# A change to a kernel

A Trainium2 kernel in raw Bass. Each change is traced through the code before it is run; then its result is given, and at the end why.

## The inputs

From the reference program:

~~~python
kernel_name = 'mk_gps_d1_gnn_r8_17e58e'
~~~

The reference program's inputs, by name, type and shape:

~~~text
x: float32 [1250, 512]
src: int32 [21250]
dst: int32 [21250]
edge_weight: float32 [21250]
L0_gnn_Wm: float32 [512, 256]
L0_gnn_bm: float32 [256]
L0_gnn_W1: float32 [512, 128]
L0_gnn_b1: float32 [128]
L0_gnn_gamma: float32 [128]
L0_gnn_beta: float32 [128]
L0_gnn_W2: float32 [128, 512]
L0_gnn_b2: float32 [512]
L0_mix_Wq: float32 [512, 512]
L0_mix_bq: float32 [512]
L0_mix_Wk: float32 [512, 512]
L0_mix_bk: float32 [512]
L0_mix_Wv: float32 [512, 512]
L0_mix_bv: float32 [512]
L0_mix_Wp: float32 [512, 512]
L0_mix_bp: float32 [512]
L0_ffn_Ws: float32 [512, 8]
L0_ffn_bs: float32 [8]
L0_ffn_W1: float32 [8, 512, 256]
L0_ffn_b1: float32 [8, 256]
L0_ffn_W2: float32 [8, 256, 512]
L0_ffn_b2: float32 [8, 512]
~~~

## The kernel

This version passes the check below. Parts that the changes do not touch are left out, as marked.

~~~python
from contextlib import ExitStack
import numpy as np
import concourse.bass as bass
import concourse.mybir as mybir
F32 = mybir.dt.float32
I32 = mybir.dt.int32
F16 = mybir.dt.float16
F32R = mybir.dt.float32r
ALU = mybir.AluOpType
ACT = mybir.ActivationFunctionType
X = mybir.AxisListType.X
N, D, NE = 1250, 512, 21250
TP, NT = 125, 10
KD = D // 128
H, DH = 8, 64
MD, GH = D // 2, D // 4
E, F = 8, 256
KF = F // 128
EC = NE // TP
CH = 128
NC = (N + E * (CH - 1)) // CH
RING = 8
PADID = 2000
W_ROW = D + 4
R_P, R_RS, R_NM = D, D + 1, D + 2
LN_EPS = 1e-5
WIN = 250
NW = N // WIN
AW = WIN + 1
NB = NT * NW
GC = 10
NG = EC // GC
# ... lines 33 to 38 stand in the diff
WB0, WBANKS, IDLE_IN, IDLE_OUT = 2, 4, 6, 7
TRASH, SPARE = NB * AW, 4
HALF = 112
RUN_UP = 12
CONSTS, CW = {}, 0
for _n, _w in (("ident", 128), ("ones", 128), ("cols", WIN), ("buck", NB), ("chunks", 2), ("trash", 1),
               ("tag", NT), ("prefer", NT * E), ("chunk", NC * E), ("eps", 1)):
    CONSTS[_n] = (CW, _w)
    CW += _w
HALVES, HW = {}, 0
for _n, _w in (("ones", TP), ("before", TP), ("strip", 2 * (NG + 1)), ("upto", NG)):
    HALVES[_n] = (HW, _w)
    HW += _w
BIAS, BW = {}, 0
for _n, _w in (("q", D), ("k", D), ("p", D), ("g2", D), ("s", E), ("m", MD)):
    BIAS[_n] = (BW, _w)
    BW += _w
# ... lines 56 to 68 left out
def build(nc, x, edge_src, edge_dst, edge_w, consts, halves, biases, small, fold, wqkv, wp, bvt, w1f, w2f, b2f, out):
    with ExitStack() as ctx:
        def sb(name, shape, dt=F32):
            return ctx.enter_context(nc.sbuf_tensor(name, shape, dt))
        def sem(name):
            return ctx.enter_context(nc.semaphore(name))
        slots = nc.dram_tensor("slots", [SLOTS, RW], F32).ap()
# ... lines 76 to 84 left out
        def const(name):
            a, w = CONSTS[name]
            return cst[:, a:a + w]
# ... lines 88 to 90 left out
        def bias(name):
# ... lines 92 to 96 left out
        ident, ones = const("ident"), const("ones")
        ones_row, zero_col = half("ones")[0:1, :], half("before")[0:1, 0:1]
        base = (nc.sbuf_usable_end - 4 * REGION) // 32 * 32
        def place(name, col, shape, dt=F32):
            return nc.alloc_sbuf_tensor_at(name, shape, dt, offset=base + 4 * col)
        w_raw = place("w_raw", 0, [128, KD, WN])
        w_hi = place("w_hi", 6144, [128, KD, WP], F32R)
        w_lo = place("w_lo", 13312, [128, KD, WP], F32R)
        q_sb = place("q_sb", 20480, [TP, NT, D])
        k_sb = place("k_sb", 25600, [TP, 2, D])
        v_sb = place("v_sb", 26624, [TP, 2, KD, 129])
        xT_hi = place("xT_hi", 27656, [128, 2, KD, TP], F32R)
        xT_lo = place("xT_lo", 28656, [128, 2, KD, TP], F32R)
        msg = place("msg", 29656, [TP, NT, MD])
        fld = place("fld", 29656, [128, FW])
        wp_raw = place("wp_raw", 32216, [128, KD, D])
        wp_hi = place("wp_hi", 34264, [128, KD, D], F32R)
        wp_lo = place("wp_lo", 36312, [128, KD, D], F32R)
        qT = place("qT", 0, [128, KD, N])
        ao = k_sb
        E0 = 34264
        hot = place("hot", E0, [TP, EC, NB], F16)
        record = place("record", E0 + 4256, [TP, EC, RW])
        src_i = place("src_i", E0 + 4936, [TP, EC], I32)
        dst_i = place("dst_i", E0 + 5112, [TP, EC], I32)
        wraw = place("wraw", E0 + 5288, [TP, EC])
        s_hi = place("s_hi", E0 + 5464, [TP, EC], I32)
        d_hi = place("d_hi", E0 + 5640, [TP, EC], I32)
        bucket = place("bucket", E0 + 5816, [TP, EC])
        slot_i = place("slot_i", E0 + 5992, [TP, EC], I32)
        row_i = place("row_i", E0 + 6168, [TP, EC], I32)
        picked = place("picked", E0 + 6344, [TP, GC, NB])
        of_b = place("of_b", E0 + 6344, [TP, 4, 2, NB])
        zeros = place("zeros", E0 + 6344, [128, 172])
        adj = place("adj", 0, [TP, (NB + SPARE) * AW])
# ... lines 132 to 139 stand in the diff
        upd = place("upd", 27584, [TP, 2, D])
        x2T = place("x2T", 28608, [128, 2, KD, TP])
        w1_sb = [place("w1a", 36568, [128, KD // 2, E * F]), place("w1b", 20480, [128, KD // 2, E * F])]
        w2_hi = place("w2_hi", 0, [128, KF, E * D], F32R)
        w2_raw = place("w2_raw", 8192, [128, KF, E * D])
        w2_lo = place("w2_lo", 8192, [128, KF, E * D], F32R)
        b2_sb = place("b2_sb", 16384, [128, E * D])
        row_hot = place("row_hot", 25136, [TP, NT, CH], F16)
        chunk_tag = place("chunk_tag", 25776, [TP, NT, NC], F16)
        rec_c = rec_all[:, 0:RING * W_ROW].rearrange("p (r n) -> p r n", r=RING)
        h_sb = place("h_sb", 25864, [128, 2, F])
        hT = place("hT", 26376, [128, 2, KF, CH])
        hT_hi = place("hT_hi", 26888, [128, 2, KF, CH], F32R)
        hT_lo = place("hT_lo", 27400, [128, 2, KF, CH], F32R)
        chunk_hot = place("chunk_hot", 24576, [TP, NT, NC])
        own = place("own", 24752, [1, NC, E])
        logit = place("logit", 24888, [TP, NT, E])
        eq = place("eq", 24968, [TP, NT, E])
        oh = place("oh", 25048, [TP, NT, E])
        xs = place("xs", 29656, [128, 2, D])
        xsT = place("xsT", 30680, [128, 2, KD, CH])
        y_sb = place("y_sb", 31704, [128, 2, D])
        o_sb = place("o_sb", 32728, [128, 2, D])
        top = sb("top", [TP, 4])
        stat = sb("stat", [TP, NT, 6])
        mv = sb("mv", [TP, NT, 2])
        std = sb("std", [TP, NT])
        rstd = sb("rstd", [TP, NT])
        factors = sb("factors", [TP, NT, 4])
        hmax = sb("hmax", [TP, 2, H])
        hsum = sb("hsum", [TP, 2, H])
        hrec = sb("hrec", [TP, 2, H])
        ctxd = sb("ctxd", [128, 4, 130])
        rden = sb("rden", [TP, 2, 2, 2])
# ... lines 174 to 179 stand in the diff
        at_i = sb("at_i", [8, 128], I32)
        rs = sb("rs", [TP, NT])
        rse = sb("rse", [TP, NT])
        rinv = sb("rinv", [TP, NT])
        valid = sb("valid", [TP, NT])
        oh16 = sb("oh16", [TP, NT, E], F16)
        best = sb("best", [TP, NT])
        lmax = sb("lmax", [TP, NT])
        psm = sb("psm", [TP, NT])
        cnt_i = sb("cnt_i", [TP, 2, E], I32)
        cnt = sb("cnt", [TP, 4, E])
        pos_i = sb("pos_i", [TP, NT], I32)
        ownf = sb("ownf", [1, NC])
        own_i = sb("own_i", [1, NC], I32)
        posf = sb("posf", [TP, 2, NT])
        rc_i = sb("rc_i", [TP, 2, NT], I32)
# ... lines 196 to 198 left out
        banks = ctx.enter_context(nc.psum_tensor("banks", [128, 8, 512], F32))
        bank = [banks[:, i, :] for i in range(8)]
# ... lines 201 to 208 left out
        def hid_at(w):
            return bank[3 + w][:, 0:WIN]
        def upd_at(t):
            return bank[2 + t % 2][0:TP, :]
        def x2_at(t):
            return bank[4 + t % 2]
        def piece(a, i):
            half = E * D // 2
            return a[:, i // 2, i % 2 * half:(i % 2 + 1) * half]
        w1g = fld[:, FOLD["w1g"][0]:FOLD["w1g"][0] + KD * GH].rearrange("p (a k n) -> p a k n", a=2, k=2)
        wmt = fld[:, 0:2 * D].rearrange("p (k n) -> p k n", k=2)
        bm_col = fld[:, FOLD["bm"][0]:FOLD["bm"][0] + 2]
        ld_const, ld_half, ld_edge, ld_w, ld_bias, ld_small, ld_fold = (
            sem("ld_const"), sem("ld_half"), sem("ld_edge"), sem("ld_w"), sem("ld_bias"), sem("ld_small"),
            sem("ld_fold"))
        ld_x = [sem("ld_x0"), sem("ld_x1")]
        ld_wp, ld_w1, ld_b2, ld_bias2 = sem("ld_wp"), sem("ld_w1"), sem("ld_b2"), sem("ld_bias2")
        ld_wk = [sem(f"ld_wk{k}") for k in range(KD)]
        ld_w2k = [sem(f"ld_w2k{i}") for i in range(4)]
        ld_rec = [sem(f"ld_rec{r}") for r in range(RING)]
# ... lines 229 to 236 stand in the diff
        pre_ps, pick_ok, lot_ok = sem("pre_ps"), sem("pick_ok"), sem("lot_ok")
        fold_ps, fold_hi, fold_ok, foldb_ok = sem("fold_ps"), sem("fold_hi"), sem("fold_ok"), sem("foldb_ok")
        w_hi_ok, w_lo_ok, xT_lo_ok, wp_hi_ok, wp_lo_ok, aoT_lo_ok = (
            sem("w_hi_ok"), sem("w_lo_ok"), sem("xT_lo_ok"), sem("wp_hi_ok"), sem("wp_lo_ok"), sem("aoT_lo_ok"))
        stat_ok, var_ok, std_ok, xn_ok, xT_ps, xT_ok = (
            sem("stat_ok"), sem("var_ok"), sem("std_ok"), sem("xn_ok"), sem("xT_ps"), sem("xT_ok"))
        q_ps, k_ps, v_ps, m_ps = sem("q_ps"), sem("k_ps"), sem("v_ps"), sem("m_ps")
        q_got, k_got, v_ok, m_ok = sem("q_got"), sem("k_got"), sem("v_ok"), sem("m_ok")
        shifted, exp_ok, soft_ok, qT_ps, qT_ok, ctx_ps, ctx_ok, ctx_ok1, ctxd_zero = (
            sem("shifted"), sem("exp_ok"), sem("soft_ok"), sem("qT_ps"), sem("qT_ok"), sem("ctx_ps"), sem("ctx_ok"),
            sem("ctx_ok1"), sem("ctxd_zero"))
        row_ps, row_ok, bp_ok = sem("row_ps"), sem("row_ok"), sem("bp_ok")
        num_ps, num_used, ao_ok, aoT_ps, aoT_ok, mix_ps, mix_ok = (
            sem("num_ps"), sem("num_used"), sem("ao_ok"), sem("aoT_ps"), sem("aoT_ok"), sem("mix_ps"), sem("mix_ok"))
        adj_zero, chunk_ok, chunk_ps, win_ok = sem("adj_zero"), sem("chunk_ok"), sem("chunk_ps"), sem("win_ok")
        rinv_ok, even_ok, odd_ok, turn_ps, turn_a, turn_v = (
            sem("rinv_ok"), sem("even_ok"), sem("odd_ok"), sem("turn_ps"), sem("turn_a"), sem("turn_v"))
        hid_ps, hidc_ok, hn_ps, hvar_ok, hstd_ok, hn_ok, hT_ps, hidT_ok, upd_ps, upd_ok, relu_ok, x1_ok = (
            sem("hid_ps"), sem("hidc_ok"), sem("hn_ps"), sem("hvar_ok"), sem("hstd_ok"), sem("hn_ok"), sem("hT_ps"),
            sem("hidT_ok"), sem("upd_ps"), sem("upd_ok"), sem("relu_ok"), sem("x1_ok"))
        var2_ok, std2_ok, x2_ok, x2T_ps, x2T_ok, log_ps, log_ok, lexp_ok, oh_ok, rank_ps = (
            sem("var2_ok"), sem("std2_ok"), sem("x2_ok"), sem("x2T_ps"), sem("x2T_ok"), sem("log_ps"),
            sem("log_ok"), sem("lexp_ok"), sem("oh_ok"), sem("rank_ps"))
        fac_ok, fac_st, tab_ok, ctab_ps, id_ok, exp_of = (
            sem("fac_ok"), sem("fac_st"), sem("tab_ok"), sem("ctab_ps"), sem("id_ok"), sem("exp_of"))
        w2_hi_ok, w2_lo_ok, w2_lo_ok0, hT_hi_ok, hT_lo_ok = (
            sem("w2_hi_ok"), sem("w2_lo_ok"), sem("w2_lo_ok0"), sem("hT_hi_ok"), sem("hT_lo_ok"))
        xs_ok, xsT_ps, xsT_ok, h_ps, h_ok, hc_ps, gelu_ok, y_ps, y_ok, o_ok = (
            sem("xs_ok"), sem("xsT_ps"), sem("xsT_ok"), sem("h_ps"), sem("h_ok"), sem("hc_ps"), sem("gelu_ok"),
            sem("y_ps"), sem("y_ok"), sem("o_ok"))
        v_step = sem("v_step")
# ... lines 268 to 271 left out
        def ctx_copies(copy, h):
            s = slice(64 * h, 64 * h + 64)
            got = bank[7][s, 0:387].rearrange("p (k n) -> p k n", k=3)
            copy(ctxd[s, 0:3, s], got[:, :, s])
            copy(ctxd[s, 0:3, 128 + h], got[:, :, 128])
# ... lines 277 to 280 left out
        def _(sp):
# ... lines 282 to 285 left out
            split(sp, lambda a, b: wraw[a:b], lambda a, b: edges(edge_w)[a:b], ld_w)
            sp.dma_start(cst[:, :], consts).then_inc(ld_const, 16)
            sp.dma_start(hlf[:, :], halves).then_inc(ld_half, 16)
            sp.wait_ge(zeros_set, 1)
            slots_v = slots.rearrange("(p a n) k -> p a (n k)", p=128, a=5)
            sp.dma_start(slots_v, zeros[:, :].unsqueeze(1).to_broadcast([128, 5, 172])).then_inc(slot_zero, 16)
# ... lines 292 to 301 left out
            sp.dma_start(bia[:, BIAS1:BIAS2], biases[BIAS1:BIAS2].partition_broadcast(128)).then_inc(ld_bias2, 16)
            sp.dma_start(sml[:, :], small).then_inc(ld_small, 16)
            sp.wait_ge(mix_ps, NT)
            sp.wait_ge(slot_st, 16 * EC)
            sp.dma_start(got[:, :, :], slots.rearrange("(p c) k -> p c k", p=128)).then_inc(ld_got, 16)
            sp.dma_start(w1_sb[0][:, :, :], w1f[:, 0:KD // 2, :]).then_inc(ld_w1, 16)
            sp.wait_ge(hid_ps, NW)
            for i in range(4):
                sp.dma_start(piece(w2_raw, i), piece(w2f, i)).then_inc(ld_w2k[i], 16)
            sp.dma_start(w1_sb[1][:, :, :], w1f[:, KD // 2:KD, :]).then_inc(ld_w1, 16)
            sp.dma_start(b2_sb[:, :], b2f.partition_broadcast(128)).then_inc(ld_b2, 16)
            for t in range(NT):
                sp.wait_ge(x1_ok, t + 1)
                split(sp, lambda a, b: x1_rows[t * TP + a:t * TP + b, 0:D], lambda a, b: rec[a:b, t, :], x1_st)
            sp.wait_ge(fac_ok, 1)
            sp.dma_start(x1_rows.rearrange("(t p) n -> p t n", p=TP)[:, :, D:W_ROW],
                         factors[:, :, :]).then_inc(fac_st, 16)
# ... lines 319 to 326 stand in the diff
                for c in range(g * GC, (g + 1) * GC):
                    pool.indirect_dma_start(slots, bass.IndirectOffsetOnAxis(ap=row_i[:, c:c + 1], axis=0),
                                            record[:, c, :], None).then_inc(slot_st, 16)
            pool.wait_ge(bp_ok, NT)
            for t in range(NT):
                pool.wait_ge(relu_ok, t + 1)
                pool.tensor_tensor(rec[:, t, :], rec[:, t, :], upd[:, t % 2, :], ALU.add).then_inc(x1_ok, 1)
            pool.wait_ge(w2_hi_ok, 1)
            pool.tensor_tensor(piece(w2_lo, 0), piece(w2_raw, 0), piece(w2_hi, 0), ALU.subtract).then_inc(w2_lo_ok0, 1)
            pool.wait_ge(x1_st, 32 * NT)
            pool.wait_ge(fac_st, 16)
            pool.wait_ge(id_ok, 1)
            def gather(c):
                if c >= RING:
                    pool.wait_ge(o_ok, c - RING + 1)
                pool.indirect_dma_start(rec_c[:, c % RING, :], None, x1_rows,
                                        bass.IndirectOffsetOnAxis(ap=get_i[:, c:c + 1], axis=0)
# ... lines 344 to 346 left out
            for c in range(NC):
                pool.wait_ge(o_ok, c + 1)
                pool.indirect_dma_start(out, bass.IndirectOffsetOnAxis(ap=out_i[:, c:c + 1], axis=0),
# ... lines 350 to 356 left out
        def _(pe):
            pe.wait_ge(ld_const, 16)
            pe.wait_ge(ld_half, 16)
            pe.wait_ge(top_col, 1)
            pe.transpose(bank[3][0:1, 0:TP], top[:, 0:1], ident[0:TP, 0:TP]).then_inc(top_row, 1)
# ... lines 362 to 368 left out
            pe.wait_ge(top_val, 1)
            pe.matmul(bank[4][0:TP, 0:1], ones[0:1, 0:TP], top[0:1, 2:3], start=True, stop=True).then_inc(top_bc, 1)
            pe.wait_ge(count_ok, 1)
            pe.matmul(bank[3][0:TP, 256:256 + NB], half("ones")[0:NG + 1, :], counts[:, :],
                      start=True, stop=True).then_inc(total_ps, 1)
            def prefix(g):
# ... lines 375 to 378 left out
                pe.matmul(p3, half("before")[0:TP, :], hg, start=True, stop=False, skip_group_check=True)
                for s in range(1, GC):
                    pe.matmul(p3[:, s:GC, :], half("ones")[0:TP, :], hg[:, 0:GC - s, :], start=False, stop=False,
                              skip_group_check=True)
                if g == 0:
                    pe.wait_ge(first_ok, 1)
                pe.matmul(p3, half("upto")[0:NG + 1, g:g + 1].to_broadcast([NG + 1, TP]),
                          counts[:, :].unsqueeze(1).to_broadcast([NG + 1, GC, NB]), start=False, stop=True,
                          skip_group_check=True).then_inc(pre_ps, 1)
# ... lines 388 to 390 left out
            for m in range(KD):
                for k in range(2):
                    mm = pe.matmul(bank[(5, 7)[m // 2]][:, m % 2 * MD:(m % 2 + 1) * MD].rearrange("p (a n) -> p a n", a=2),
                                   wmt[:, k, m * 128:(m + 1) * 128], w1g[:, :, k, :],
                                   start=(k == 0 and m % 2 == 0), stop=(k == 1), skip_group_check=True)
            mm.then_inc(fold_ps, 1)
            pe.wait_ge(top_sb, 1)
# ... lines 398 to 443 left out
            def context(t):
# ... lines 445 to 454 left out
                for k in range(KD):
                    kk = k_sb[:, r, k * 128:(k + 1) * 128]
                    first, last = t == 0 and k == 0, t == NT - 1
                    mm = pe.matmul(ctx_at(k), kk, v_sb[:, r, k, :], start=first or (t == 0 and k == 3), stop=last,
                                   skip_group_check=True)
# ... lines 460 to 520 left out
            pe.wait_ge(row_ok, 1)
            pe.wait_ge(mix_ok, NT)
            pe.wait_ge(slot_st, 16 * EC)
            for _ in range(RUN_UP):
                pe.matmul(bank[0][:, 0:WIN], ident, const("cols"), start=True, stop=True)
            at = [pe.alloc_register(f"pe_at{i}") for i in range(2 * BATCH)]
            for c in range(NCH):
                i = c % BATCH
                if i == 0:
                    h, o = c // HALF, c % HALF
                    n = min(BATCH, NCH - c)
                    pe.load(at[0:n], at_i[h:h + 1, o:o + n])
                    pe.load(at[BATCH:BATCH + n], at_i[2 + h:3 + h, o:o + n])
                b_in = pe.snap(at[i], min_val=WB0, max_val=WB0 + WBANKS - 1)
                b_new = pe.snap(at[BATCH + i], min_val=WB0, max_val=IDLE_IN)
                if c >= WBANKS:
                    pe.wait_ge(win_ok, c - WBANKS + 1)
# ... lines 538 to 545 stand in the diff
                if n >= 3:
                    m = n - 3
                    pe.wait_ge(turn_a if m % 2 == 0 else turn_v, m // 2 + 1)
                for j in range(lo, hi):
                    mm = pe.transpose(turn_at(n)[0:TP, (j - lo) * TP:(j - lo + 1) * TP],
                                      adjw[:, t, j // 2, j % 2 * TP:(j % 2 + 1) * TP], ident[0:TP, 0:TP])
                mm.then_inc(turn_ps, 1)
            def inward(t):
                for w in range(NW):
                    pe.matmul(hid_at(w), msg[:, t, GH:MD], adjw[:, t, w, 0:WIN], start=(t == 0),
                              stop=False, skip_group_check=True)
            pe.wait_ge(mix_ok, NT)
            pe.wait_ge(win_ok, NCH)
            for t in range(NT):
                pe.wait_ge(even_ok if t % 2 == 0 else odd_ok, t // 2 + 1)
                for part_ in range(3):
                    adj_turn(t, part_)
                inward(t)
            ws = little("ws").rearrange("p (k e) -> p k e", k=KD)
            def outward(w, half_):
                for j in range(5 * half_, 5 * half_ + 5):
                    mm = pe.matmul(hid_at(w), msg[:, j, 0:GH], adjT[:, j, w * WIN:(w + 1) * WIN], start=False,
                                   stop=(j == NT - 1), skip_group_check=True)
# ... lines 569 to 598 left out
            def route(t):
                pe.wait_ge(x2T_ok, t + 1)
                pe.wait_ge(hidT_ok, min(t // 2 + 3, NW))
                for k in range(KD):
                    mm = pe.matmul(bank[1][0:TP, 256 + t * E:256 + (t + 1) * E], x2T[:, t % 2, k, :], ws[:, k, :],
                                   start=(k == 0), stop=(k == KD - 1), skip_group_check=True)
# ... lines 605 to 626 left out
            for t in range(NT):
                n = NT - t
                mm = pe.matmul(bank[7][0:TP, (t + 1) * E:(NT + 1) * E].rearrange("p (a e) -> p a e", a=n),
                               half("ones")[0:TP, :], oh16[:, t:t + 1, :].to_broadcast([TP, n, E]), start=(t == 0),
                               stop=False, skip_group_check=True)
            mm = pe.matmul(bank[7][0:TP, 0:NT * E], half("before")[0:TP, :], oh16[:, :, :].rearrange("p t e -> p (t e)"),
                           start=False, stop=True, skip_group_check=True)
# ... lines 634 to 645 left out
            def up(c):
# ... lines 647 to 650 left out
                for k in range(KD):
                    mm = pe.matmul(bank[1][:, 0:F], xsT[:, c % 2, k, :], w1_sb[k // 2][:, k % 2, bass.ds(e * F, F)],
# ... lines 653 to 662 left out
            def down(c, e):
# ... lines 664 to 670 left out
                split_product(bank[3 + c % 2][:, :],
                              [((hT_hi[:, c % 2, f, :], hT_lo[:, c % 2, f, :]),
                                (w2_hi[:, f, bass.ds(e * D, D)], w2_lo[:, f, bass.ds(e * D, D)]))
# ... lines 674 to 685 left out
                e = e_next
        @block.vector
        def _(dve):
            steps = [0]
            def own_step(ins):
                ins.then_inc(v_step, 1)
                steps[0] += 1
                dve.wait_ge(v_step, steps[0])
            dve.wait_ge(ld_edge, 64)
            dve.tensor_scalar(s_hi[:, :], src_i[:, :], float(DIV), None, ALU.mult)
            own_step(dve.tensor_scalar(d_hi[:, :], dst_i[:, :], float(DIV), None, ALU.mult))
            dve.tensor_scalar(s_hi[:, :], s_hi[:, :], 17, None, ALU.logical_shift_right)
            own_step(dve.tensor_scalar(d_hi[:, :], d_hi[:, :], 18, None, ALU.logical_shift_right))
            dve.scalar_tensor_tensor(bucket[:, :], s_hi[:, :], float(NW), d_hi[:, :], ALU.mult, ALU.add)
            dve.scalar_tensor_tensor(record[:, :, 0], s_hi[:, :], -float(TP), src_i[:, :], ALU.mult, ALU.add)
            dve.scalar_tensor_tensor(record[:, :, 1], d_hi[:, :], -float(WIN), dst_i[:, :], ALU.mult, ALU.add)
# ... lines 702 to 708 stand in the diff
                dve.tensor_tensor(hot[:, a:b, :], const("buck")[0:TP, :].unsqueeze(1).to_broadcast([TP, b - a, NB]),
                                  bucket[:, a:b].unsqueeze(2).to_broadcast([TP, b - a, NB]),
                                  ALU.is_equal).then_inc(hot_ok, 1)
                if i == 0:
                    dve.wait_ge(top_row, 1)
                    own_step(dve.tensor_reduce(top[0:1, 1:2], bank[3][0:1, 0:TP], X, ALU.max))
                    dve.tensor_scalar(top[0:1, 2:3], top[0:1, 1:2], 0.0, -1.0, ALU.max, ALU.mult).then_inc(top_val, 1)
            dve.wait_ge(count_ps, 1)
            with nc.allow_low_precision(reason="whole numbers up to GC * TP, exact in float16"):
                dve.tensor_reduce(counts[:, :], bank[2][0:NG + 1, 0:GC * NB].rearrange("p (c b) -> p b c", c=GC), X,
                                  ALU.add).then_inc(count_ok, 1)
            dve.memset(prs[:, 2, :], 0.0)
            dve.wait_ge(top_bc, 1)
            dve.tensor_copy(top[:, 3:4], bank[4][0:TP, 0:1]).then_inc(top_sb, 1)
            dve.wait_ge(total_ps, 1)
            own_step(dve.tensor_scalar(pr_i[:, 0, :], bank[3][0:TP, 256:256 + NB], float(CH - 1), None, ALU.add))
# ... lines 725 to 728 left out
            own_step(dve.tensor_tensor(prs[0:1, 2, :], prs[0:1, 1, :], prs[0:1, 0, :], ALU.subtract))
            dve.tensor_scalar(counts[0:1, :], prs[0:1, 2, :], float(CH), None, ALU.mult).then_inc(first_ok, 1)
            def pick(g):
                dve.wait_ge(pre_ps, g + 1)
                own_step(dve.tensor_tensor(picked[:, :, :], pre_at(g).rearrange("p (c b) -> p c b", c=GC),
                                           hot[:, g * GC:(g + 1) * GC, :], ALU.mult))
# ... lines 735 to 737 left out
            def finish_lot(i):
# ... lines 739 to 742 left out
                own_step(dve.tensor_scalar(bucket[:, a:b], s_hi[:, a:b], -float(SLOTS - 1), None, ALU.mult))
                dve.scalar_tensor_tensor(row_i[:, a:b], slot_i[:, a:b], float(NCH), bucket[:, a:b], ALU.mult,
# ... lines 745 to 750 left out
            chunks = const("chunks")[0:TP, :].unsqueeze(2).to_broadcast([TP, 2, NB])
            dve.tensor_scalar(some[:, :], prs[:, 0, :], 0.0, None, ALU.is_gt)
            dve.tensor_tensor(of_b[:, 0, :, :], ends, chunks, ALU.is_le)
            dve.tensor_tensor(of_b[:, 2, :, :], ends, chunks, ALU.is_equal)
            own_step(dve.scalar_tensor_tensor(of_b[:, 3, :, :], ends, -1.0, chunks, ALU.add, ALU.is_equal))
            own_step(dve.tensor_tensor(of_b[:, 1, :, :], of_b[:, 0, :, :],
                                       some[:, :].unsqueeze(1).to_broadcast([TP, 2, NB]), ALU.mult))
            own_step(dve.tensor_reduce(of_c[:, 0:4, :], of_b[:, :, :, :], X, ALU.add))
            dve.tensor_copy(bank_i[:, 0, :], of_c[:, 1, :])
            dve.tensor_scalar(of_c[:, 4, :], of_c[:, 0, :], float(NB - 1), float(AW), ALU.min, ALU.mult)
            own_step(dve.tensor_scalar(of_c[:, 2:4, :], of_c[:, 2:4, :], 1.0, None, ALU.min))
            dve.tensor_copy(of_c[0:1, 2, 0:1], ones[0:1, 0:1])
            own_step(dve.tensor_scalar(bank_i[:, 1, :], bank_i[:, 0, :], WBANKS - 1, None, ALU.bitwise_and))
            own_step(dve.tensor_scalar(of_c[:, 0, :], bank_i[:, 1, :], float(WB0), None, ALU.add))
            dve.scalar_tensor_tensor(of_b[:, 0, 0, 0:2], of_c[:, 0, :], -float(IDLE_IN), of_c[:, 2, :], ALU.add, ALU.mult)
            dve.scalar_tensor_tensor(of_b[:, 0, 0, 2:4], of_c[:, 0, :], -float(IDLE_OUT), of_c[:, 3, :], ALU.add, ALU.mult)
            own_step(dve.scalar_tensor_tensor(of_b[:, 0, 0, 4:6], of_c[:, 4, :], const("trash")[0:TP, :], of_c[:, 3, :],
                                              ALU.subtract, ALU.mult))
            dve.tensor_scalar(of_c[:, 1, :], of_b[:, 0, 0, 0:2], float(IDLE_IN), None, ALU.add)
            dve.tensor_scalar(of_c[:, 2, :], of_b[:, 0, 0, 2:4], float(IDLE_OUT), None, ALU.add)
            own_step(dve.tensor_scalar(of_c[:, 3, :], of_b[:, 0, 0, 4:6], const("trash")[0:TP, :], None, ALU.add))
# ... lines 772 to 785 left out
            dve.tensor_copy(bias("m"), bank[4][0:TP, 0:MD]).then_inc(foldb_ok, 1)
            dve.wait_ge(own_ps, 1)
            dve.tensor_copy(at_i[:, 0:TP], bank[3][0:8, 0:TP]).then_inc(at_ok, 1)
            for k in range(KD):
                dve.wait_ge(w_hi_ok, k + 1)
                dve.tensor_tensor(w_lo[:, k, 0:WN], w_raw[:, k, :], w_hi[:, k, 0:WN], ALU.subtract).then_inc(w_lo_ok, 1)
            for i in range(2):
                dve.wait_ge(fold_hi, i + 1)
                dve.tensor_tensor(w_lo[:, 2 * i:2 * i + 2, WN:WP], bank[(5, 7)[i]][:, :].rearrange("p (k n) -> p k n", k=2),
                                  w_hi[:, 2 * i:2 * i + 2, WN:WP], ALU.subtract).then_inc(fold_ok, 1)
            dve.wait_ge(std_ok, 1)
            own_step(dve.reciprocal(rstd[:, :], std[:, :]))
            def norm(t):
                if t >= 2:
                    dve.wait_ge(xT_ps, t - 1)
                dve.tensor_scalar(xn[:, t % 2, :], rec[:, t, 0:D], mv[:, t, 0:1], rstd[:, t:t + 1],
                                  ALU.subtract, ALU.mult).then_inc(xn_ok, 1)
            def xT_split(t):
                dve.wait_ge(xT_ok, t + 1)
                dve.tensor_tensor(xT_lo[:, t % 2, :, :], bank[0][:, 0:KD * TP].rearrange("p (k n) -> p k n", k=KD),
                                  xT_hi[:, t % 2, :, :], ALU.subtract).then_inc(xT_lo_ok, 1)
# ... lines 807 to 813 left out
            for t in range(NT):
# ... lines 815 to 818 left out
                def shift(i, b, a, ps, got_):
                    dve.wait_ge(ps, t + 1)
                    dve.tensor_tensor(a, bank[3 + i][0:TP, :], bias(b), ALU.add).then_inc(got_, 1)
                    dve.wait_ge(got_, t + 1)
                    own_step(dve.tensor_reduce(hmax[:, i, :], heads[i], X, ALU.max))
                    dve.tensor_tensor(heads[i], heads[i], hmax[:, i, :].unsqueeze(2).to_broadcast([TP, H, DH]),
                                      ALU.subtract).then_inc(shifted, 1)
# ... lines 826 to 839 left out
                dve.tensor_tensor(msg[:, t, :], bank[6][0:TP, 0:MD], bias("m"), ALU.add).then_inc(m_ok, 1)
                dve.wait_ge(exp_ok, 2 * t + 2)
                own_step(dve.reciprocal(hrec[:, :, :], hsum[:, :, :]))
                for i in range(2):
                    last = dve.tensor_tensor(heads[i], heads[i], hrec[:, i, :].unsqueeze(2).to_broadcast([TP, H, DH]),
                                             ALU.mult)
                last.then_inc(soft_ok, 1)
            dve.wait_ge(wp_hi_ok, 1)
            for k in range(KD):
                dve.tensor_tensor(wp_lo[:, k, :], wp_raw[:, k, :], wp_hi[:, k, :], ALU.subtract).then_inc(wp_lo_ok, 1)
            dve.wait_ge(ctx_ps, NT)
            ctx_copies(dve.tensor_copy, 0).then_inc(ctx_ok, 1)
            def aoT_split(t):
                dve.wait_ge(aoT_ok, t + 1)
                dve.tensor_tensor(xT_lo[:, t % 2, :, :], bank[5 + t % 2][:, 0:KD * TP].rearrange("p (k n) -> p k n", k=KD),
                                  xT_hi[:, t % 2, :, :], ALU.subtract).then_inc(aoT_lo_ok, 1)
            def attend(t):
# ... lines 857 to 859 left out
                for hf in range(2):
                    last = dve.reciprocal(rden[:, hf, :, :], num_at(t, hf)[:, :, 128:130])
                own_step(last)
                for hf in range(2):
                    last = dve.tensor_tensor(
                        ao[:, t % 2, hf * 256:(hf + 1) * 256].rearrange("p (k h d) -> p k h d", k=2, h=2),
                        num_at(t, hf)[:, :, 0:128].rearrange("p k (h d) -> p k h d", h=2),
                        rden[:, hf, :, :].unsqueeze(3).to_broadcast([TP, 2, 2, DH]), ALU.mult)
                last.then_inc(num_used, 1)
                dve.wait_ge(num_used, t + 1)
                dve.tensor_tensor(ao[:, t % 2, :], ao[:, t % 2, :], q_sb[:, t, :], ALU.add).then_inc(ao_ok, 1)
            def mix_add(t):
                dve.wait_ge(mix_ps, t + 1)
                dve.tensor_tensor(rec[:, t, :], rec[:, t, :], bank[t % 2][0:TP, :], ALU.add).then_inc(mix_ok, 1)
            for t in range(NT):
                attend(t)
                if t == 0:
                    dve.wait_ge(row_ps, 1)
                    dve.wait_ge(ld_bias2, 16)
                    dve.tensor_tensor(bias("p"), bias("p"), bank[6][0:TP, :], ALU.add).then_inc(row_ok, 1)
                if t >= 1:
                    aoT_split(t - 1)
                if t >= 2:
                    mix_add(t - 2)
            aoT_split(NT - 1)
            dve.wait_ge(num_ps, NT)
            dve.wait_ge(m_ps, NT)
# ... lines 887 to 893 stand in the diff
            dve.wait_ge(ld_got, 16)
            for c in range(NCH):
# ... lines 896 to 903 stand in the diff
            own_step(dve.tensor_scalar(rse[:, :], rs[:, :], 1e-6, None, ALU.add))
            own_step(dve.reciprocal(rinv[:, :], rse[:, :]))
            dve.engine_nop().then_inc(rinv_ok, 1)
            def turn_copy(n):
                t, part_ = n // 3, n % 3
                lo, hi = (0, 4, 8)[part_], (4, 8, 10)[part_]
                dve.wait_ge(turn_ps, n + 1)
                dve.tensor_copy(adjT[:, lo:hi, t * TP:(t + 1) * TP],
                                turn_at(n)[0:TP, 0:(hi - lo) * TP].rearrange("p (j n) -> p j n", j=hi - lo)
                                ).then_inc(turn_v, 1)
            def scale_adj(t):
                a = adjw[:, t, :, 0:WIN]
                dve.tensor_scalar(a, a, rinv[:, t:t + 1], None, ALU.mult).then_inc(odd_ok, 1)
            scale_adj(1)
            for t in range(NT):
                if t % 2 == 0 and t + 3 < NT:
# ... lines 920 to 923 left out
            def hid_var(w):
                dve.wait_ge(hn_ps, w + 1)
                for i in range(2):
                    last = dve.bn_stats(stat[:, 2 * w + i, :], bank[0][0:TP, i * GH:(i + 1) * GH])
                own_step(last)
                for i in range(2):
                    last = dve.bn_aggr(mv[:, 2 * w + i, :], stat[:, 2 * w + i, :])
                last.then_inc(hvar_ok, 1)
            def hid_norm(w):
# ... lines 933 to 936 left out
                for i in range(2):
                    t = 2 * w + i
                    last = dve.tensor_scalar(hid[:, w % 2, i, :], bank[0][0:TP, i * GH:(i + 1) * GH], mv[:, t, 0:1],
                                             rstd[:, t:t + 1], ALU.subtract, ALU.mult)
                last.then_inc(hn_ok, 1)
            def upd_bias(t):
# ... lines 943 to 945 left out
                dve.tensor_tensor(upd[:, t % 2, :], upd_at(t), bias("g2"), ALU.add).then_inc(upd_ok, 1)
            def x1_norm(t):
# ... lines 948 to 953 left out
                dve.tensor_scalar(xn[:, t % 2, :], rec[:, t, :], mv[:, t, 0:1], None, ALU.subtract).then_inc(x2_ok, 1)
# ... lines 955 to 970 left out
            own_step(dve.scalar_tensor_tensor(factors[:, :, 2], mv[:, :, 0], -1.0, rstd[:, :], ALU.mult, ALU.mult))
            def over_e(a):
                return a.unsqueeze(2).to_broadcast([TP, NT, E])
            dve.wait_ge(log_ps, NT)
            own_step(dve.tensor_tensor(logit[:, :, :], bank[1][0:TP, 256:256 + NT * E].rearrange("p (t e) -> p t e", t=NT),
                                       over_e(rstd[:, :]), ALU.mult))
            own_step(dve.tensor_tensor(logit[:, :, :], logit[:, :, :],
                                       bias("s").unsqueeze(1).to_broadcast([TP, NT, E]), ALU.add))
            own_step(dve.tensor_reduce(lmax[:, :], logit[:, :, :], X, ALU.max))
            dve.tensor_tensor(eq[:, :, :], logit[:, :, :], over_e(lmax[:, :]), ALU.is_equal)
            own_step(dve.tensor_tensor(logit[:, :, :], logit[:, :, :], over_e(lmax[:, :]), ALU.subtract))
            prefer = const("prefer")[0:TP, :].rearrange("p (t e) -> p t e", t=NT)
            dve.memset(cnt[:, 2, :], 0.0).then_inc(log_ok, 1)
            own_step(dve.tensor_tensor(eq[:, :, :], eq[:, :, :], prefer, ALU.mult))
            own_step(dve.tensor_reduce(best[:, :], eq[:, :, :], X, ALU.max))
            dve.tensor_tensor(oh16[:, :, :], prefer, over_e(best[:, :]), ALU.is_equal).then_inc(oh_ok, 1)
            dve.tensor_tensor(oh[:, :, :], prefer, over_e(best[:, :]), ALU.is_equal)
# ... lines 988 to 996 left out
            own_step(dve.tensor_tensor(cnt[:, 3, :], cnt[:, 1, :], cnt[:, 0, :], ALU.subtract))
            own_step(dve.tensor_scalar(cnt[:, 3, :], cnt[:, 3, :], float(CH), None, ALU.mult))
            own_step(dve.tensor_tensor(eq[:, :, :], bank[7][0:TP, 0:NT * E].rearrange("p (t e) -> p t e", t=NT),
                                       cnt[:, 3:4, :].to_broadcast([TP, NT, E]), ALU.add))
            own_step(dve.tensor_tensor(eq[:, :, :], eq[:, :, :], oh[:, :, :], ALU.mult))
# ... lines 1002 to 1006 left out
            dve.tensor_tensor(row_hot[:, :, :], const("cols")[0:TP, 0:CH].unsqueeze(1).to_broadcast([TP, NT, CH]),
                              posf[:, 0, :].unsqueeze(2).to_broadcast([TP, NT, CH]), ALU.is_equal)
            own_step(dve.tensor_tensor(chunk_hot[:, :, :], const("cols")[0:TP, 0:NC].unsqueeze(1).to_broadcast([TP, NT, NC]),
                                       posf[:, 1, :].unsqueeze(2).to_broadcast([TP, NT, NC]), ALU.is_equal))
            dve.tensor_tensor(chunk_tag[:, :, :], chunk_hot[:, :, :],
                              const("tag")[0:TP, :].unsqueeze(2).to_broadcast([TP, NT, NC]), ALU.mult).then_inc(tab_ok, 1)
            own_step(dve.tensor_tensor(own[:, :, :], cnt[0:1, 1:2, :].to_broadcast([1, NC, E]),
                                       const("chunk")[0:1, :].rearrange("p (c e) -> p c e", c=NC), ALU.is_le))
# ... lines 1015 to 1017 left out
            own_step(dve.tensor_scalar(idf[:, :], bank[6][:, 0:NC], -1.0, float(PADID), ALU.mult, ALU.add))
# ... lines 1019 to 1025 left out
            def finish(c):
                e = dve.value_load(own_i[0:1, c:c + 1], min_val=0, max_val=E - 1)
                dve.wait_ge(y_ps, c + 1)
                dve.tensor_tensor(y_sb[:, c % 2, :], bank[3 + c % 2][:, :], b2_sb[:, bass.ds(e * D, D)],
# ... lines 1030 to 1033 left out
                dve.scalar_tensor_tensor(o_sb[:, c % 2, :], y_sb[:, c % 2, :],
                                         rec_c[:, c % RING, R_P:R_P + 1], rec_c[:, c % RING, 0:D], ALU.mult, ALU.add).then_inc(o_ok, 1)
            def hT_split(c):
                dve.wait_ge(hT_hi_ok, c + 1)
                dve.tensor_tensor(hT_lo[:, c % 2, :, :], hT[:, c % 2, :, :], hT_hi[:, c % 2, :, :],
                                  ALU.subtract).then_inc(hT_lo_ok, 1)
            for i in range(1, 4):
                dve.wait_ge(w2_hi_ok, i + 1)
                dve.tensor_tensor(piece(w2_lo, i), piece(w2_raw, i), piece(w2_hi, i),
                                  ALU.subtract).then_inc(w2_lo_ok, 1)
            dve.wait_ge(exp_of, 1)
            dve.wait_ge(ld_b2, 16)
            h_copy(0)
            for c in range(NC):
                hT_split(c)
                if c + 1 < NC:
                    h_copy(c + 1)
                dve.wait_ge(ld_rec[c % RING], 16 * (c // RING + 1))
                finish(c)
        @block.scalar
# ... lines 1054 to 1060 stand in the diff
            act.wait_ge(fold_ps, 1)
            for i in range(2):
                act.activation(w_hi[:, 2 * i:2 * i + 2, WN:WP], bank[(5, 7)[i]][:, :].rearrange("p (k n) -> p k n", k=2),
                               ACT.Copy).then_inc(fold_hi, 1)
            act.wait_ge(var_ok, NT)
            act.activation(std[:, :], mv[:, :, 1], ACT.Sqrt, bias=const("eps")[0:TP, :]).then_inc(std_ok, 1)
            def x_copy(t):
                act.wait_ge(xT_ps, t + 1)
                if t >= 2:
                    act.wait_ge(m_ps, t - 1)
                act.activation(xT_hi[:, t % 2, :, :],
                               bank[0][:, 0:KD * TP].rearrange("p (k n) -> p k n", k=KD), ACT.Copy).then_inc(xT_ok, 1)
            def q_copy(t):
                act.wait_ge(qT_ps, t + 1)
                if t == 0:
                    act.wait_ge(w_lo_ok, KD)
                act.activation(qT[:, :, t * TP:(t + 1) * TP],
                               bank[0][:, 0:KD * TP].rearrange("p (k n) -> p k n", k=KD), ACT.Copy).then_inc(qT_ok, 1)
            x_copy(0)
            for t in range(NT):
                if t + 1 < NT:
                    x_copy(t + 1)
                for i, a in enumerate((q_sb[:, t, :], k_sb[:, t % 2, :])):
                    act.wait_ge(shifted, 2 * t + i + 1)
                    for h in range(H):
                        ah = a[:, h * DH:(h + 1) * DH]
                        last = act.activation(ah, ah, ACT.Exp, accum_out=hsum[:, i, h:h + 1])
                    last.then_inc(exp_ok, 1)
                if t == NT - 2:
                    act.wait_ge(ld_wp, 32)
                    act.wait_ge(pick_ok, NG)
                    act.activation(wp_hi[:, :, :], wp_raw[:, :, :], ACT.Copy).then_inc(wp_hi_ok, 1)
# ... lines 1093 to 1095 left out
                act.activation(v_sb[:, t % 2, :, 0:128], bank[5][0:TP, :].rearrange("p (k n) -> p k n", k=KD),
                               ACT.Copy).then_inc(v_ok, 1)
# ... lines 1098 to 1102 left out
            ctx_copies(lambda dst, src: act.activation(dst, src, ACT.Copy), 1).then_inc(ctx_ok1, 1)
            act.wait_ge(m_ps, NT)
            for t in range(NT):
# ... lines 1106 to 1108 left out
                act.activation(xT_hi[:, t % 2, :, :],
                               bank[5 + t % 2][:, 0:KD * TP].rearrange("p (k n) -> p k n", k=KD),
                               ACT.Copy).then_inc(aoT_ok, 1)
# ... lines 1112 to 1115 left out
            for c in range(NCH):
# ... lines 1117 to 1123 left out
                w = act.snap(at[BATCH + i], min_val=0, max_val=TRASH + (SPARE - 1) * AW)
                act.wait_ge(chunk_ps, c + 1)
                if c >= SPARE:
                    act.wait_ge(win_ok, c - SPARE + 1)
                act.activation(adj[:, bass.ds(w, AW)].unsqueeze(1), banks[0:TP, bass.ds(b_out, 1), 0:AW], ACT.Copy
                               ).then_inc(win_ok, 1)
            def scale_adj(t):
                a = adjw[:, t, :, 0:WIN]
                act.activation(a, a, ACT.Copy, scale=rinv[:, t:t + 1]).then_inc(even_ok, 1)
            def turn_copy(n):
# ... lines 1134 to 1136 left out
                act.activation(adjT[:, lo:hi, t * TP:(t + 1) * TP],
                               turn_at(n)[0:TP, 0:(hi - lo) * TP].rearrange("p (j n) -> p j n", j=hi - lo),
                               ACT.Copy).then_inc(turn_a, 1)
# ... lines 1140 to 1148 left out
            def hid_copy(w):
# ... lines 1150 to 1152 left out
                act.activation(hidc[:, w % 2, :], hid_at(w), ACT.Identity, bias=little("g1")).then_inc(hidc_ok, 1)
            def hid_std(w):
                act.wait_ge(hvar_ok, w + 1)
                act.activation(std[:, 2 * w:2 * w + 2], mv[:, 2 * w:2 * w + 2, 1], ACT.Sqrt,
                               bias=const("eps")[0:TP, :]).then_inc(hstd_ok, 1)
            def hid_relu(w):
# ... lines 1159 to 1161 left out
                act.activation(hidT[:, w % 2, :], bank[1][:, 0:WIN], ACT.Relu, bias=little("beta"),
# ... lines 1163 to 1166 left out
            def x2_copy(t):
# ... lines 1168 to 1170 left out
                act.activation(x2T[:, t % 2, :, :],
                               x2_at(t)[:, 0:KD * TP].rearrange("p (k n) -> p k n", k=KD), ACT.Copy).then_inc(x2T_ok, 1)
            def w2_high(i):
                act.wait_ge(ld_w2k[i], 16)
                act.activation(piece(w2_hi, i), piece(w2_raw, i), ACT.Copy).then_inc(w2_hi_ok, 1)
# ... lines 1176 to 1188 left out
            act.activation(std[:, :], mv[:, :, 1], ACT.Sqrt, bias=const("eps")[0:TP, :]).then_inc(std2_ok, 1)
            w2_high(0)
            act.wait_ge(log_ok, 1)
            act.activation(logit[:, :, :], logit[:, :, :], ACT.Exp).then_inc(lexp_ok, 1)
            def xs_norm(c):
# ... lines 1194 to 1196 left out
                act.activation(xs[:, c % 2, :], rec_c[:, c % RING, 0:D], ACT.Identity, bias=rec_c[:, c % RING, R_NM:R_NM + 1],
                               scale=rec_c[:, c % RING, R_RS:R_RS + 1]).then_inc(xs_ok, 1)
            def xs_copy(c):
# ... lines 1200 to 1202 left out
                act.activation(xsT[:, c % 2, :, :], bank[7 * (c % 2)][:, :].rearrange("p (k n) -> p k n", k=KD),
                               ACT.Copy).then_inc(xsT_ok, 1)
            def gelu(c):
# ... lines 1206 to 1209 left out
                for f in range(KF):
                    b1 = little("b1").rearrange("p (f e) -> p f e", f=KF)
                    act.activation(hT[:, c % 2, f, :], bank[2][:, f * CH:(f + 1) * CH], ACT.Gelu,
                                   bias=b1[:, f, bass.ds(e, 1)]).then_inc(gelu_ok, 1)
                act.wait_ge(gelu_ok, 2 * c + 2)
                act.activation(hT_hi[:, c % 2, :, :], hT[:, c % 2, :, :], ACT.Copy).then_inc(hT_hi_ok, 1)
            for i in range(1, 4):
                w2_high(i)
            act.activation(std[:, 0:1], const("eps")[0:TP, :], ACT.Gelu)
# ... lines 1219 to 1230 left out
def constants():
# ... lines 1232 to 1237 left out
    put("ones", 1.0)
    put("cols", np.arange(WIN)[None, :])
    put("buck", np.arange(NB)[None, :])
    put("chunks", p[:, None] + HALF * np.arange(2)[None, :])
    put("trash", TRASH + p[:, None] % SPARE * AW)
# ... lines 1243 to 1247 left out
def half_constants():
# ... lines 1249 to 1253 left out
    put("ones", 1.0)
# ... lines 1255 to 1291 left out
~~~

## The check

Each version is built for the chip and then run in the instruction-level simulator with its race detector on. The run must end, and the outputs must be finite and agree with the reference within bounds. A version can fail by a data race, a semaphore race, a deadlock, NaN or inf, wrong values, a read of memory that it has not written, or a refusal by the build. The simulator fills memory that was never written with NaN and refuses most reads of bytes that still belong to an earlier tile.

## Change 1, to the kernel above

~~~diff
--- before.py
+++ after.py
@@ -33,6 +33,7 @@
 NCH = (NE + NB * (CH - 1)) // CH
 SLOTS = NCH * CH
 RW = 4
+WT = 2
 DIV = 1049
 BATCH = 16
 RB = 6
@@ -132,8 +133,8 @@
         adjw = adj[:, 0:NB * AW].rearrange("p (t w n) -> p t w n", t=NT, w=NW)
         adjT = place("adjT", 13560, [TP, NT, N])
         got = place("got", 32216, [128, NCH, RW])
-        s_hot = place("s_hot", 33272, [128, RB, 126])
-        d_hot = place("d_hot", 34032, [128, RB, 252])
+        s_hot = place("s_hot", 33088, [128, RB, WT, 126], F32R)
+        d_hot = place("d_hot", 34608, [128, RB, 252], F32R)
         hidc = place("hidc", 26064, [128, 2, WIN])
         hid = place("hid", 26568, [TP, 2, 2, GH])
         hidT = place("hidT", 27080, [128, 2, WIN])
@@ -174,6 +175,7 @@
         counts = sb("counts", [NG + 1, NB], F16)
         pr_i = sb("pr_i", [TP, 2, NB], I32)
         prs = sb("prs", [TP, 3, NB])
+        w_part = sb("w_part", [TP, EC], F32R)
         some = sb("some", [TP, NB])
         of_c = sb("of_c", [TP, 5, 2])
         bank_i = sb("bank_i", [TP, 2, 2], I32)
@@ -229,8 +231,9 @@
         ld_got = sem("ld_got")
         slot_zero, slot_st, x1_st = sem("slot_zero"), sem("slot_st"), sem("x1_st")
         out_st = [sem("out_st0"), sem("out_st1")]
-        zeros_set, top_col, top_row, top_val, top_bc, top_sb, w_exp = (
-            sem("zeros_set"), sem("top_col"), sem("top_row"), sem("top_val"), sem("top_bc"), sem("top_sb"), sem("w_exp"))
+        zeros_set, top_col, top_row, top_val, top_bc, top_sb, w_exp, w_high, w_rest = (
+            sem("zeros_set"), sem("top_col"), sem("top_row"), sem("top_val"), sem("top_bc"), sem("top_sb"), sem("w_exp"),
+            sem("w_high"), sem("w_rest"))
         hot_ok, count_ps, count_ok, total_ps, first_ok, own_ok, own_ps, at_ok = (
             sem("hot_ok"), sem("count_ps"), sem("count_ok"), sem("total_ps"), sem("first_ok"), sem("own_ok"),
             sem("own_ps"), sem("at_ok"))
@@ -319,8 +322,11 @@
         @block.gpsimd
         def _(pool):
             pool.memset(zeros[:, :], 0.0).then_inc(zeros_set, 1)
+            pool.wait_ge(w_high, 1)
+            pool.tensor_copy(record[:, :, 2], w_part[:, :]).then_inc(w_rest, 1)
+            pool.tensor_tensor(record[:, :, 3], wraw[:, :], w_part[:, :], ALU.subtract).then_inc(w_rest, 1)
             pool.wait_ge(slot_zero, 16)
-            pool.wait_ge(w_exp, 1)
+            pool.wait_ge(w_rest, 2)
             for g in range(NG):
                 if g == 0 or lot_of[g] != lot_of[g - 1]:
                     pool.wait_ge(lot_ok, lot_of[g] + 1)
@@ -538,8 +544,10 @@
                 pe.matmul(banks[0:TP, bass.ds(b_new, 1), AW + 1:AW + 2], ones_row, zero_col, start=True, stop=False,
                           skip_group_check=True)
                 pe.wait_ge(chunk_ok, c + 1)
-                pe.matmul(banks[0:TP, bass.ds(b_in, 1), 0:AW], s_hot[:, c % RB, 0:TP], d_hot[:, c % RB, 0:AW],
-                          start=False, stop=True, skip_group_check=True).then_inc(chunk_ps, 1)
+                for i in range(WT):
+                    mm = pe.matmul(banks[0:TP, bass.ds(b_in, 1), 0:AW + 1], s_hot[:, c % RB, i, 0:TP],
+                                   d_hot[:, c % RB, 0:AW + 1], start=False, stop=(i == WT - 1), skip_group_check=True)
+                mm.then_inc(chunk_ps, 1)
             def adj_turn(t, part_):
                 n = 3 * t + part_
                 lo, hi = (0, 4, 8)[part_], (4, 8, 10)[part_]
@@ -702,7 +710,6 @@
             dve.wait_ge(ld_w, 32)
             own_step(dve.tensor_reduce(top[:, 0:1], wraw[:, :], X, ALU.max))
             dve.engine_nop().then_inc(top_col, 1)
-            dve.memset(record[:, :, 3], 0.0)
             dve.wait_ge(ld_const, 16)
             for i in range(4):
                 a, b = 4 * GC * i, (4 * GC * (i + 1) if i < 3 else EC)
@@ -887,7 +894,8 @@
             dve.memset(adj[:, :], 0.0).then_inc(adj_zero, 1)
             mix_add(NT - 2)
             mix_add(NT - 1)
-            dve.memset(d_hot[:, :, WIN:AW], 1.0)
+            dve.tensor_copy(d_hot[:, :, WIN:AW], ones[:, 0:RB].unsqueeze(2))
+            dve.tensor_scalar(d_hot[:, :, AW:AW + 1], ones[:, 0:RB].unsqueeze(2), 0.0, None, ALU.mult)
             for t in range(NT):
                 dve.wait_ge(mix_ok, t + 1)
                 dve.tensor_tensor(rec[:, t, :], rec[:, t, :], bias("p"), ALU.add).then_inc(bp_ok, 1)
@@ -896,8 +904,10 @@
                 if c >= RB:
                     dve.wait_ge(chunk_ps, c - RB + 1)
                 dve.tensor_scalar(d_hot[:, c % RB, 0:WIN], const("cols"), got[:, c, 1:2], None, ALU.is_equal)
-                dve.tensor_scalar(s_hot[:, c % RB, 0:TP], const("cols")[:, 0:TP], got[:, c, 0:1], got[:, c, 2:3],
-                                  ALU.is_equal, ALU.mult).then_inc(chunk_ok, 1)
+                for i in range(WT):
+                    last = dve.tensor_scalar(s_hot[:, c % RB, i, 0:TP], const("cols")[:, 0:TP], got[:, c, 0:1],
+                                             got[:, c, 2 + i:3 + i], ALU.is_equal, ALU.mult)
+                last.then_inc(chunk_ok, 1)
             dve.wait_ge(win_ok, NCH)
             own_step(dve.tensor_reduce(rs[:, :], adjw[:, :, :, WIN], X, ALU.add))
             dve.tensor_scalar(valid[:, :], rs[:, :], 0.0, None, ALU.is_gt)
@@ -1054,7 +1064,9 @@
         def _(act):
             act.wait_ge(ld_w, 32)
             act.wait_ge(top_sb, 1)
-            act.activation(record[:, :, 2], wraw[:, :], ACT.Exp, bias=top[:, 3:4]).then_inc(w_exp, 1)
+            act.activation(wraw[:, :], wraw[:, :], ACT.Exp, bias=top[:, 3:4]).then_inc(w_exp, 1)
+            act.wait_ge(w_exp, 1)
+            act.activation(w_part[:, :], wraw[:, :], ACT.Copy).then_inc(w_high, 1)
             for k in range(KD):
                 act.wait_ge(ld_wk[k], 16)
                 act.activation(w_hi[:, k, 0:WN], w_raw[:, k, :], ACT.Copy).then_inc(w_hi_ok, 1)
~~~

### Trace

1. The hunks, in order.
- `WT = 2`: a new constant.
- `s_hot` moves to column 33088, shape [128, 6, 2, 126], F32R; `d_hot` moves to 34608, F32R.
- `w_part` [125, 170] F32R: a new SBUF tensor.
- New semaphores `w_high`, `w_rest`.
- GpSimd: waits `w_high`, writes `record[:, :, 2]` and `record[:, :, 3]`, then waits `w_rest` 2 in place of `w_exp`.
- PE: two matmuls per chunk into `banks[0:TP, b_in, 0:252]`, `chunk_ps` on the second.
- DVE: the memset of `record[:, :, 3]` is removed.
- DVE: `d_hot` column 250 comes from `ones`, column 251 from `ones * 0`.
- DVE: two `s_hot` planes per chunk, `chunk_ok` on the second.
- ACT: Exp in place on `wraw`, wait `w_exp`, Copy into `w_part`, increment `w_high`.

2. Placement, in 4-byte columns. NB = 50, NCH = (21250 + 50·127) // 128 = 215; SLOTS = 27520, and 128·5·172/4 = 27520 agrees with the zeroing DMA. `got` spans 32216 to 33076. `s_hot` spans 33088 to 33088 + 1512 = 34600, `d_hot` 34608 to 36120. Do they meet a neighbour? `w1a` starts at 36568 and `msg` ends at 29656 + 2560 = 32216, so none of the live tensors overlaps. `w_part` adds 680 bytes a partition; the total cannot be formed since `REGION` is left out.

3. Earlier owners of the new range. 33088 to 36120 covers parts of `wp_raw` (32216 to 34264), `wp_hi` (34264 to 36312), and `hot` (34264 to 38514). The old range 33272 to 35544 lay in the same three tensors. Are their last readers done before DVE writes? `d_hot` is first written after `mix_add(NT - 1)`, which holds `dve.wait_ge(mix_ps, t + 1)` with t = 9, so the matmuls up to that increment are complete. `hot` is last read in `pick`, and `act.wait_ge(pick_ok, NG)` precedes `wp_hi`. `record` starts at 38520, beyond the new tensors. Later owner: `o_sb` ends at 33752 and is written by DVE long after `dve.wait_ge(win_ok, NCH)`.

4. ACT's in-place Exp. `wraw` is read earlier by `dve.tensor_reduce(top[:, 0:1], wraw[:, :], X, ALU.max)`. Can ACT overwrite it first? The chain is `own_step`, `top_col`, PE transpose, `top_row`, `top_val`, `top_bc`, `top_sb`, and `act.wait_ge(top_sb, 1)` ends it. The Copy reads `wraw` on the same engine, and `act.wait_ge(w_exp, 1)` stands between the two. `w_exp` is incremented once and now has one printed waiter. No other printed line reads `wraw` as raw weights.

5. GpSimd's two writes. `pool.wait_ge(w_high, 1)` orders both behind the Copy and so behind the Exp. The copy writes field 2 and the subtraction field 3 of `record`: interleaved but disjoint bytes, and neither reads what the other writes. DVE writes fields 0 and 1, also disjoint. All operands are in SBUF, as GpSimd requires. GpSimd reads `w_part` under its F32R name, written under that name by ACT. The Trainium skill does not say whether GpSimd accepts an F32R input; DVE reads such inputs in `w_lo`, and this stays an open risk with no printed refusal. `w_rest` has a single wait, for 2, the full count, so both increments are needed to meet it.

6. Can the new early wait deadlock? GpSimd's `zeros` memset comes before `wait_ge(w_high, 1)`, so `zeros_set` reaches SP. `w_high` depends on `ld_w`, `ld_const`, `ld_half`, `ld_edge` and the PE and DVE chain of step 4. The first three DMAs are issued before `sp.wait_ge(zeros_set, 1)`; the `ld_edge` loads are in lines left out. The printed chain contains no GpSimd instruction, and GpSimd already waited on `w_exp` one line later.

7. The removed memset. It carried no wait and no increment. Field 3 is now written for all 125 × 170 records by GpSimd, and the scatter follows `pool.wait_ge(w_rest, 2)`. Unused slots keep the zeros of the `slot_zero` DMA, so `got[:, c, 2]` and `got[:, c, 3]` are finite in every row.

8. Late readers of `wraw`. Its columns 39552 to 39722 lie inside `wp_lo` (36312 to 38360)? No: 39552 is past 38360. They lie inside `w1a` (36568 to 40664), whose load follows `sp.wait_ge(slot_st, 16 * EC)`, and every scatter is issued after `w_rest` reached 2. That wait closes GpSimd's read of `wraw`.

9. The constant columns of `d_hot`. `ones[:, 0:6].unsqueeze(2)` is [128, 6, 1], matching `d_hot[:, :, 250:251]` and `d_hot[:, :, 251:252]`; 251 is the last of 252 columns. DVE has waited on `ld_const`. Columns 0 to 249 come per chunk, so all 252 columns that PE reads are written under the name `d_hot`. These two writes carry no increment, like the memset they replace; PE reads them after `chunk_ok`, raised by a later DVE instruction. The Trainium skill, page "PSUM — Partial Sum Buffer", calls the VectorE queue strict FIFO and says an engine-attached increment fires on completion; many instructions separate the two here.

10. The ring. Chunk 0 writes slot 0, planes 0 and 1 from `got` fields 2 and 3; `chunk_ok` becomes 1 on the plane 1 write, the last of three. Chunk 6 waits `chunk_ps` 1 and reuses slot 0. Chunk 214 uses slot 4 and waits `chunk_ps` 209. `chunk_ps` now rides on the second matmul; the Trainium skill, page "TensorE: Matmul & The Clock Gate", states that matmuls start and end in program order, so it covers the first. Both semaphores still count one per chunk, to 215.

11. PSUM column 251. The clearing matmul writes `AW + 1:AW + 2`, column 252, with `start=True`; the data matmuls now write 0 to 251, so they do not touch it. Is column 251 an accumulation onto unwritten data? `const("trash")` logic forces chunk 0 to open its bank, and each bucket's first chunk selects its own bank as `b_new`. Per the PSUM page above, that start clears the bits of the whole bank on the four quadrants that 125 partitions cover. Plane 0 then overwrites columns 0 to 251, and plane 1 adds. Column 251 receives zeros and ACT copies only `0:AW`. The width 252 is even and fits a bank.

12. Values. Plane 0 holds the rounded weight, plane 1 the remainder `wraw - w_part`; `d_hot` holds 0 and 1, exact in any rounding. The sum of both products gives the weight up to the rounding of the small remainder, the scheme used for `w_hi` and `w_lo`. Both matmul operands are F32R and written as F32R by DVE. The row sum in column 250 gets both planes too.

13. Weighing. No printed line gives a race, a cycle, an unwritten read or a wrong sum. The riskiest new accesses are the in-place Exp on `wraw`, closed by `act.wait_ge(top_sb, 1)` before it and `act.wait_ge(w_exp, 1)` after it, and the scatter's read of field 3, closed by `pool.wait_ge(w_rest, 2)`. What remains possible is a build refusal over F32R operands on GpSimd or in the matmul with a register-held bank. The version is expected to pass.

Verdict before the run: it passes the check (chance of passing: 72 in 100).

### Result

The version passed the check. It also gave the right result on a Trainium2 chip.

## Why change 1 passed

A near version read memory that it had not written, or went out of bounds:

~~~text
RuntimeError: Attempt to read data for sbuf tensor record_64 (id: 28) accessed memory that's potentially conflicting with
  - record_r_65 (line 102, 
~~~

From that version to this one:

~~~diff
--- before.py
+++ after.py
@@ -119,5 +119,4 @@
         hot = place("hot", E0, [TP, EC, NB], F16)
         record = place("record", E0 + 4256, [TP, EC, RW])
-        record_r = place("record_r", E0 + 4256, [TP, EC, RW], F32R)
         src_i = place("src_i", E0 + 4936, [TP, EC], I32)
         dst_i = place("dst_i", E0 + 5112, [TP, EC], I32)
@@ -177,4 +176,5 @@
         pr_i = sb("pr_i", [TP, 2, NB], I32)
         prs = sb("prs", [TP, 3, NB])
+        w_part = sb("w_part", [TP, EC], F32R)
         some = sb("some", [TP, NB])
         of_c = sb("of_c", [TP, 5, 2])
@@ -324,7 +324,8 @@
             pool.memset(zeros[:, :], 0.0).then_inc(zeros_set, 1)
             pool.wait_ge(w_high, 1)
-            pool.tensor_tensor(record_r[:, :, 3], wraw[:, :], record_r[:, :, 2], ALU.subtract).then_inc(w_rest, 1)
+            pool.tensor_copy(record[:, :, 2], w_part[:, :]).then_inc(w_rest, 1)
+            pool.tensor_tensor(record[:, :, 3], wraw[:, :], w_part[:, :], ALU.subtract).then_inc(w_rest, 1)
             pool.wait_ge(slot_zero, 16)
-            pool.wait_ge(w_rest, 1)
+            pool.wait_ge(w_rest, 2)
             for g in range(NG):
                 if g == 0 or lot_of[g] != lot_of[g - 1]:
@@ -1066,5 +1067,5 @@
             act.activation(wraw[:, :], wraw[:, :], ACT.Exp, bias=top[:, 3:4]).then_inc(w_exp, 1)
             act.wait_ge(w_exp, 1)
-            act.activation(record_r[:, :, 2], wraw[:, :], ACT.Copy).then_inc(w_high, 1)
+            act.activation(w_part[:, :], wraw[:, :], ACT.Copy).then_inc(w_high, 1)
             for k in range(KD):
                 act.wait_ge(ld_wk[k], 16)
~~~

The delicate spot is how the rounded weight and its remainder enter `record`, which the scatter reads as `record[:, c, :]`, all four fields under one name. The passing version rounds into a tensor of its own, `act.activation(w_part[:, :], wraw[:, :], ACT.Copy)`. GpSimd then writes `record[:, :, 2]` and `record[:, :, 3]` under the name `record`, and `pool.wait_ge(w_rest, 2)` holds the scatter until both writes are complete.

The near version placed `record_r`, F32R, at the same column `E0 + 4256` and wrote fields 2 and 3 through it. Those bytes then belonged to `record_r`, and the message refuses a read of `record_64` that conflicts with `record_r_65`. The refused reader is likely the first scatter; the message does not print the instruction.

The rule comes from the message and the check's description, not from a skill page: for most reads, bytes read under one tensor's name must last have been written under that name. Ordering was not the fault, since `w_high` and `pool.wait_ge(w_rest, 1)` ordered the near version's writes before the scatter. That version on the chip: not run. Other overlapping places, such as `picked` over `zeros`, are rewritten under the new name before they are read.

The trace in hindsight. The forecast was right. Steps 5 and 7 decided it: fields 2 and 3 are written under the name `record`, ahead of `pool.wait_ge(w_rest, 2)`. The trace did not single this out; step 13 closed the scatter's read by ordering alone.

Step 11 is false in "`const("trash")` logic forces chunk 0 to open its bank": that line is `dve.tensor_copy(of_c[0:1, 2, 0:1], ones[0:1, 0:1])`; `trash` feeds ACT's offset into `adj`.

Steps 5 and 13 wrongly leave an F32R input on GpSimd as an open risk: the printed kernel, which passes, already reads F32R `w2_hi` there in `pool.tensor_tensor(piece(w2_lo, 0), piece(w2_raw, 0), piece(w2_hi, 0), ALU.subtract)`. The build and the chip run settle the other F32R doubt, the matmul with a register-held bank. Step 3 (readers of `wp_hi` before `mix_ps`), step 6 (`ld_edge`) and step 11 (filling of `at_i`) rested on left-out lines.

To carry over. When a change puts values of a second dtype into fields of a tensor that is later read whole, check that each field is written under the name the reader uses; the simulator refuses most reads of bytes last written through an alias placed at the same offset.
